# A change to a kernel

A Trainium2 kernel in raw Bass. Each change is traced through the code before it is run; then its result is given, and at the end why.

## The inputs

From the reference program:

~~~python
kernel_name = 'mk_seq_postln_d1_jaxref_r8_22b9d2'
_drawn_inputs = setup_inputs
def setup_inputs(seed: int=0):
    np.random.seed(seed)
    _w = jnp.asarray
    def _L0_attn_setup():
        import jax, jax.numpy as jnp
        import numpy as np
        B, S, E, H = (8, 128, 128, 16)
        EPS = 0.001
        key = jax.random.key(seed)
        ks = jax.random.split(key, 5)
        x = jax.random.normal(ks[0], (B, S, E), dtype=jnp.float32)
        Wq = jax.random.normal(ks[1], (E, E), dtype=jnp.float32) * 0.02
        Wk = jax.random.normal(ks[2], (E, E), dtype=jnp.float32) * 0.02
        Wv = jax.random.normal(ks[3], (E, E), dtype=jnp.float32) * 0.02
        rel_table = jax.random.normal(ks[4], (2 * S - 1, H), dtype=jnp.float32) * 0.02
        gamma = jnp.ones((E,), dtype=jnp.float32)
        beta = jnp.zeros((E,), dtype=jnp.float32)
        return {'x': x, 'Wq': Wq, 'Wk': Wk, 'Wv': Wv, 'rel_table': rel_table, 'gamma': gamma, 'beta': beta}
    _L0_attn_in = _L0_attn_setup()
    def _L0_ffn_setup():
        import jax, jax.numpy as jnp
        import numpy as np
        TOP_K = 4
        key = jax.random.key(seed)
        ks = jax.random.split(key, 5)
        B, T, D = (2, 128, 128)
        P, PD = (32, 32)
        return {'x': jax.random.normal(ks[0], (B, T, D), dtype=jnp.float32), 'hasher_w': jax.random.normal(ks[1], (PD, D), dtype=jnp.float32) * 0.03, 'keys': jax.random.normal(ks[2], (P, PD), dtype=jnp.float32) * 0.1, 'values_down': jax.random.normal(ks[3], (P, D, PD), dtype=jnp.float32) * 0.01, 'values_up': jax.random.normal(ks[4], (P, PD, D), dtype=jnp.float32) * 0.01, 'scale': jnp.full((1,), 0.1, dtype=jnp.float32)}
    _L0_ffn_in = _L0_ffn_setup()
    _d = {'L0_attn_x': _L0_attn_in['x'], 'L0_attn_Wq': _L0_attn_in['Wq'], 'L0_attn_Wk': _L0_attn_in['Wk'], 'L0_attn_Wv': _L0_attn_in['Wv'], 'L0_attn_rel_table': _L0_attn_in['rel_table'], 'L0_attn_gamma': _L0_attn_in['gamma'], 'L0_attn_beta': _L0_attn_in['beta'], 'L0_ffn_hasher_w': _L0_ffn_in['hasher_w'], 'L0_ffn_keys': _L0_ffn_in['keys'], 'L0_ffn_values_down': _L0_ffn_in['values_down'], 'L0_ffn_values_up': _L0_ffn_in['values_up'], 'L0_ffn_scale': _L0_ffn_in['scale']}
    _x0 = _d['L0_attn_x']
    _d['L0_attn_x'] = jax.random.normal(jax.random.fold_in(jax.random.key(seed), 1), (4, 512, 128), dtype=_x0.dtype)
    del _x0
    return _d
def setup_inputs(seed=0):
    import zlib
    import numpy as np
    out = dict(_drawn_inputs(seed))
    spreads = {'L0_attn_gamma': (1.0, 0.2), 'L0_attn_beta': (0.0, 0.1)}
    factors = {'L0_attn_Wq': 8.0,
     'L0_attn_Wk': 8.0,
     'L0_ffn_hasher_w': 42.005,
     'L0_ffn_keys': 41.407,
     'L0_ffn_values_down': 44.173,
     'L0_ffn_values_up': 40.714}
    for name, (base, spread) in spreads.items():
        noise = np.random.default_rng([zlib.crc32(name.encode()), seed]).standard_normal(out[name].shape)
        drawn = base * np.exp(spread * noise) if base else spread * noise
        out[name] = jnp.asarray(drawn.astype(out[name].dtype))
    for name, factor in factors.items():
        out[name] = (out[name] * factor).astype(out[name].dtype)
    return out
~~~

## The kernel

This version passes the check below. Parts that the changes do not touch are left out, as marked.

~~~python
import concourse.bass as bass
from concourse import mybir
from contextlib import ExitStack
def bass_postln_attention_product_key_ffn(nc, x, w_q, w_k, w_v, rel_table, gamma, beta,
                                          hasher_w, keys, values_down, values_up, ffn_scale, out):
    F32, BF16 = mybir.dt.float32, mybir.dt.bfloat16
    ALU, ACT, AX = mybir.AluOpType, mybir.ActivationFunctionType, mybir.AxisListType
    B, S, E = x.shape
    H = rel_table.shape[1]
    D = E // H
    P = 128
    C = S // P
# ... lines 13 to 15 left out
    NE, PD = keys.shape
    NJ = P // PD
    FJ = NE // NJ
# ... lines 19 to 23 left out
    SCORE_SCALE = float(E) ** -0.5
    LEAD = 7
    EARLY = (LEAD - 1) * C
    HPB = S // H
    LAST = rel_table.shape[0] - 1
    NWIN = S
    TILE = 32
    EPS_ATTENTION, EPS_LN = 1e-3, 1e-5
    FILLER, MARK = -3.0e38, 3.0e38
    def constant_from(h):
        return min(max(-(-(LAST - S + HPB + HPB * h) // HPB), 0), H)
    CG = sum(constant_from((g + 1) * J - 1) == 0 for g in range(G))
    assert B % 2 == 0 and CG == G - 2
    assert all(S - 1 - HPB * g * J + (C - 1) * P // H + HPB * constant_from((g + 1) * J - 1) < NWIN
               for g in range(CG, G)) and NWIN - P >= LAST and constant_from(H - 1) < H
    ctx = ExitStack()
    with ctx:
        def sb(name, shape, dt=F32):
            return ctx.enter_context(nc.sbuf_tensor(name, shape, dt))
# ... lines 43 to 46 left out
        ident, ident_bf = sb("ident", [P, P]), sb("ident_bf", [P, P], BF16)
        minus_half = sb("minus_half", [P, C])
        wq_sb, wk_sb, wv_sb = sb("wq_sb", [P, E]), sb("wk_sb", [P, E]), sb("wv_sb", [P, E])
        gamma_sb, beta_sb = sb("gamma_sb", [P, E]), sb("beta_sb", [P, E])
        hasher_sb, keys_sb, keys_t = sb("hasher_sb", [PD, E]), sb("keys_sb", [NE, PD]), sb("keys_t", [PD, NE])
        sim_w = sb("sim_w", [P, NE])
        down_sb = sb("down_sb", [P, NE, PD])
        up_sb = sb("up_sb", [P, FJ, E])
# ... lines 55 to 57 left out
        x_sb = sb("x_sb", [P, B, C, E])
        x_t = sb("x_t", [P, 2, S])
        parts = sb("parts", [P, B, 2, PARTS, S], BF16)
        resid = sb("resid", [P, 2, 2, S])
        v_all = sb("v_all", [P, C, H, B, D])
        v_cur = sb("v_cur", [P, C, H, TILE])
        q_stack, k_stack = sb("q_stack", [P, H, S], BF16), sb("k_stack", [P, H, S], BF16)
# ... lines 65 to 68 left out
        probs = sb("probs", [P, 2, J, S])
        o_sb = sb("o_sb", [P, S])
        rsum = sb("rsum", [P, C, J, 2])
        attn = sb("attn", [P, C, E])
        bias_t = sb("bias_t", [P, 2, S])
        bias_v = sb("bias_v", [P, C, H, B, D])
        z = sb("z", [P, C, E])
        stats, mv = sb("stats", [P, C, 6]), sb("mv", [P, C, 2])
# ... lines 77 to 83 stand in the diff
        wsum, winv = sb("wsum", [P, C]), sb("winv", [P, C])
        w_tok, w_res = sb("w_tok", [P, C, NE]), sb("w_res", [P, C, NE])
        w_parts, w_t = sb("w_parts", [P, C, PARTS, NE], BF16), sb("w_t", [PARTS * NE, S], BF16)
        spread = sb("spread", [PARTS * NE, FJ, NJ, PD], BF16)
        w_rows = sb("w_rows", [P, FJ, S])
        tanh_sb = sb("tanh_sb", [P, 3, S])
        hid = sb("hid", [P, FJ, S])
        y, y_out = sb("y", [P, C, E]), sb("y_out", [P, C, E])
        st_ps = pb("st_ps", [P, 3, S])
        sm_ps = pb("sm_ps", [P, 2, S])
        ov_ps = pb("ov_ps", [P, S])
        mi_ps = pb("mi_ps", [P, S])
        si_ps = pb("si_ps", [P, S])
        stack_dram = nc.dram_tensor("stack_dram", [B, 2, H, D * PARTS * PARTS, S], BF16, kind="Internal").ap()
# ... lines 98 to 119 left out
        misc_ready, misc_done, hidden_made = sem("misc_ready"), sem("misc_done"), sem("hidden_made")
        side_ready, side_done = sem("side_ready"), sem("side_done")
        dve_step, pool_step, act_step = sem("dve_step"), sem("pool_step"), sem("act_step")
        spread_made, w_split, w_chain = sem("spread_made"), sem("w_split"), sem("w_chain")
        tail_spread, tail_copied = sem("tail_spread"), sem("tail_copied")
        tail_made, late_step, late_pool = sem("tail_made"), sem("late_step"), sem("late_pool")
        tail_down, tail_normed = sem("tail_down"), sem("tail_normed")
        tail_up, tail_y, half_made = sem("tail_up"), sem("tail_y"), sem("half_made")
        weighed, tail_weighed = sem("weighed"), sem("tail_weighed")
        y_made, y_stored = sem("y_made"), sem("y_stored")
        def maxima_of(t, u, more):
# ... lines 131 to 147 stand in the diff
            return is_misc(n) and n[:4] != "down"
        def is_side(n):
            return n in SIDE
        FIRST, SECOND, EVERY, LAST_ONE, TAIL = ((True, False, True, False), (True, True, True, False), (True,) * 4,
                                                (True, True, False, True), (False, True, False, True))
        KINDS = [FIRST, SECOND] + [EVERY] * (B - 3) + [LAST_ONE, TAIL]
        def here(n, attention, experts, more, late):
            if n in SPREAD and not attention:
                return False
            return (late if n[:2] == "up" else attention if n in OWN else experts) and (more or n != "shift0")
        def jobs_at(kind, u):
            return (SHORT_JOBS if kind == SECOND else TAIL_JOBS if kind == TAIL else JOBS).get(u, ([], []))
        def jobs_of(kind):
            return [n for u in range(U) for half in jobs_at(kind, u) for n in half if here(n, *kind)]
        def job(t, name, counted):
            before = 0 if counted is is_side else 1
            before += sum(counted(n) for kind in KINDS[:t] for n in jobs_of(kind))
            if t == B + 1:
                return before + 1
            names = jobs_of(KINDS[t])
            return before + sum(counted(n) for n in names[:names.index(name) + 1])
        def shift_job(t, g, counted):
            if g:
                return job(t, f"shift{g}", counted)
            return 1 if is0(t) else job(t - 1, "shift0", counted)
        FIRST_HALF, SECOND_HALF = range(C // 2), range(C // 2, C)
# ... lines 174 to 176 left out
        def hidden_count(f, j):
            return f * FJ + (TAIL_DOWN.index(j) if f == B - 1 else j) + 1
# ... lines 179 to 182 left out
        def tail_y_bank(c, width=S // 2):
            first = c % 2 * P
            return (si_ps[:, first:first + width] if c < C // 2 else st_ps[:, 0, first:first + width])
        def tail_bank(j):
            return [ov_ps[:, :], mi_ps[:, :], sm_ps[:, 0, :], sm_ps[:, 1, :]][j % 4]
        def score_bank(k):
            return 1 if k == U * J - 1 else k % 3
        def scores_since(k):
            return next(n for n in range(1, 5) if score_bank((k - n) % (U * J)) == score_bank(k))
        DVE_STEPS = ["astats", "amv", "bstats", "bmv", "top", "taken", "marked", "wexp", "wsum", "winv", "w"]
        LATE_STEPS = ["cstats", "cmv"]
# ... lines 194 to 200 stand in the diff
        POOL_TAIL, LATE_POOL_TAIL = ["aeps", "apow", "beps", "bpow", "sdiff"], ["ceps", "cpow"]
        def pool_at(f, name):
            if name in LATE_POOL:
                if f < B - 2:
                    return f * len(LATE_POOL) + (LATE_POOL.index(name) + 1)
                return (B - 2) * len(LATE_POOL) + (f - (B - 2)) * len(LATE_POOL_TAIL) + (LATE_POOL_TAIL.index(name) + 1)
            return f * len(POOL_STEPS) + ((POOL_TAIL if f == B - 1 else POOL_STEPS).index(name) + 1)
        ACT_TAIL = ["tanh0", "sexp"] + [f"tanh{j}" for j in TAIL_DOWN[1:]]
        def act_at(f, name):
            return f * len(ACT_STEPS) + ((ACT_TAIL if f == B - 1 else ACT_STEPS).index(name) + 1)
        def prep_banks(b):
            return [(st_ps[:, 0, :], st_ps[:, 1, :], st_ps[:, 2, :]), (ov_ps[:, :], mi_ps[:, :], si_ps[:, :])][b % 2]
# ... lines 213 to 223 left out
        def half_of(rows, half):
            return rows[half * (S // 2):(half + 1) * (S // 2)].rearrange("(c p) e -> p c e", p=P)
        block = ctx.enter_context(nc.Block())
        @block.sync
        def _(sp):
# ... lines 229 to 236 left out
            def load_shift(t, g):
                sp.wait_ge(misc_done, shift_job(t, g, is_kept))
# ... lines 239 to 246 left out
            sp.dma_start(beta_sb[:], bass.AP(beta.tensor, 0, [[0, P], [1, E]])).then_inc(beta_loaded, 16)
# ... lines 248 to 272 left out
            sp.dma_start(gamma_sb[:], bass.AP(gamma.tensor, 0, [[0, P], [1, E]])).then_inc(rows_loaded, 16)
# ... lines 274 to 276 left out
            sp.dma_start(up_sb[:], values_up.rearrange("(j n) p d -> (n p) j d", j=FJ)).then_inc(experts_loaded, 16)
            def round_(t, attention, experts, more, late):
                if attention:
                    if not is0(t):
                        load_slice(t, G - 1)
                    load_shift(t, 1)
                    for b in [1] if t == 0 else range(2, B) if t == 1 else []:
                        sp.wait_ge(parts_written[b], 2 * PARTS * 16)
                    if more:
                        load_slice(t + 1, 0)
# ... lines 287 to 298 stand in the diff
                if attention and more:
                    load_slice(t + 1, 2)
                    load_shift(t + 1, 0)
            def store(f):
                sp.wait_ge(y_made, f + 1)
                apart(sp)
                sp.dma_start(out[f].rearrange("(c p) e -> p c e", p=P), y_out[:]).then_inc(y_stored, 16)
            rounds(sp, round_)
            store(B - 2)
# ... lines 308 to 312 left out
        def _(pool):
            def split_shift(t, g):
                n, m = t * G + g, neg_max[:, g % 2, :]
                pool.wait_ge(max_ready, n * (J * C) + J * C)
                if not (is0(t) and g == 0):
                    pool.wait_ge(misc_ready, shift_job(t, g - 1, is_misc) if g else shift_job(t - 1, G - 1, is_misc))
# ... lines 319 to 334 left out
            def norm(f, k, eps, dst, src, centre=True):
                made, done = (late_step, late_pool) if k == "c" else (dve_step, pool_step)
                m, v, scale = (late_mv, late_veps, late_rstd) if k == "c" else (mv, veps, rstd)
                pool.wait_ge(made, dve_at(f, k + "mv"))
                apart(pool)
                nc.gpsimd.tensor_scalar(v[:], m[:, :, 1], eps, None, ALU.add).then_inc(done, 1)
                if centre:
                    nc.gpsimd.tensor_tensor(dst, src, m[:, :, 0:1].to_broadcast([P, C, E]), ALU.subtract) \
                        .then_inc(done, 1)
                pool.wait_ge(done, pool_at(f, k + "eps"))
                nc.gpsimd.tensor_tensor(scale[:], v[:], minus_half[:], ALU.pow).then_inc(done, 1)
                if centre:
                    pool.wait_ge(done, pool_at(f, k + "pow"))
                    return nc.gpsimd.tensor_tensor(dst, dst, scale[:].unsqueeze(2).to_broadcast([P, C, E]), ALU.mult)
            def weigh(f, t, j):
                pool.wait_ge(hidden_made, hidden_count(f, j))
                if t < B:
                    pool.wait_ge(side_done, job(t, f"w{j}", is_side))
# ... lines 353 to 355 left out
            def split_weights(f):
                pool.wait_ge(dve_step, dve_at(f, "w"))
                if f:
                    pool.wait_ge(side_ready, job(f, "wt", is_side))
# ... lines 360 to 372 left out
            nc.gpsimd.memset(ident[:], 0.0).then_inc(consts_made, 1)
            pool.wait_ge(consts_made, 1)
            nc.gpsimd.affine_select(out=ident[:], in_=ident[:], compare_op=ALU.not_equal, fill=1.0, base=0,
# ... lines 376 to 382 left out
            nc.gpsimd.memset(sim[:, :, NE:], FILLER)
# ... lines 384 to 386 left out
            nc.gpsimd.tensor_copy(ident_bf[:], ident[:]).then_inc(consts_made, 1)
# ... lines 388 to 394 left out
            for b in range(B):
                pool.wait_ge(prep_mm, 4 * b + 1)
                nc.gpsimd.tensor_tensor(x_sb[:, b], x_sb[:, b], beta_sb[:].unsqueeze(1).to_broadcast([P, C, E]),
# ... lines 398 to 407 left out
            for i in range(PARTS):
                rows = slice(i * NE, (i + 1) * NE)
# ... lines 410 to 412 left out
                nc.gpsimd.tensor_copy(spread[rows], ident[rows, rows].rearrange("r (j n) -> r j n", j=FJ).unsqueeze(3)
                                      .to_broadcast([NE, FJ, NJ, PD])).then_inc(spread_made, 1)
            pool.wait_ge(spread_made, PARTS)
            def round_(t, attention, experts, more, late):
                f = t - 1
                if attention and not is0(t):
                    fetch_values(t, G - 1)
                if experts and attention:
                    pool.wait_ge(misc_done, job(t, f"o{PAIRS - 1}", is_kept))
                    nc.gpsimd.tensor_tensor(z[:].rearrange("p c (h d) -> p c h d", d=D),
                                            attn[:].rearrange("p c (h d) -> p c h d", d=D),
                                            bias_v[:, :, :, f, :], ALU.add).then_inc(pool_step, 1)
                if attention:
                    split_shift(t, 1)
                if experts:
                    norm(f, "a", EPS_ATTENTION, z[:], z[:]).then_inc(pool_step, 1)
                    pool.wait_ge(pool_step, pool_at(f, "ascale"))
                    nc.gpsimd.tensor_tensor(z[:], z[:], gamma_sb[:].unsqueeze(1).to_broadcast([P, C, E]),
# ... lines 431 to 443 stand in the diff
                    pool.wait_ge(dve_step, dve_at(f, "top"))
                    nc.gpsimd.tensor_tensor(sdiff[:], sim[:, :, 0:NE], top[:, :, 0:1].to_broadcast([P, C, NE]),
                                            ALU.subtract).then_inc(pool_step, 1)
                if attention:
                    if more:
                        fetch_values(t + 1, 1)
# ... lines 450 to 455 stand in the diff
                    if more:
                        fetch_values(t + 1, 2)
                        split_shift(t + 1, 0)
                    if experts:
                        for j in range(FJ // 2, FJ):
                            weigh(f, t, j)
            def late_norm(f):
                pool.wait_ge(y_stored, f * 16 + 1)
                norm(f, "c", EPS_LN, y_out[:], y[:]).then_inc(y_made, 1)
            rounds(pool, round_)
            f = B - 1
            norm(f, "a", EPS_ATTENTION, None, None, centre=False)
            norm(f, "b", EPS_LN, None, None, centre=False)
            norm(f - 1, "c", EPS_LN, None, None, centre=False)
            pool.wait_ge(dve_step, dve_at(f, "top"))
            nc.gpsimd.tensor_tensor(sdiff[:], sim[:, :, 0:NE], top[:, :, 0:1].to_broadcast([P, C, NE]),
                                    ALU.subtract).then_inc(pool_step, 1)
# ... lines 473 to 475 left out
            norm(f, "c", EPS_LN, None, None, centre=False)
            pool.wait_ge(late_pool, pool_at(f, "cpow"))
            pool.wait_ge(y_stored, f * 16 + 1)
            for c in SECOND_HALF:
# ... lines 480 to 483 left out
        def _(act):
            def copy(dst, src, scale=1.0):
                return nc.scalar.activation(dst, src, ACT.Copy, scale=scale)
            def middle_parts(b):
                for a in range(2):
                    act.wait_ge(*((last_resid, a + 1) if b == B - 1 else (resid_made, 2 * b + a + 1)))
                    copy(parts[:, b, a, 1, :], resid[:, b % 2, a]).then_inc(mid_made if b else first_mid, 1)
            for b in range(B):
                turned, q_made, k_made = prep_banks(b)
                act.wait_ge(prep_mm, 4 * b + 1)
                copy(x_t[:, b % 2, :], turned).then_inc(prep_copied, 1)
                if b >= 2:
                    middle_parts(b - 1)
                for a, made in enumerate((q_made, k_made)):
                    act.wait_ge(prep_mm, 4 * b + 2 + a)
                    copy(parts[:, b, a, 0, :], made).then_inc(prep_copied, 1)
                    if b == B - 1:
                        act.wait_ge(low_made, split_count(b - 2, a))
                        copy(resid[:, 1, a], made).then_inc(last_copied, 1)
# ... lines 503 to 505 left out
                copy(v_all[:, :, :, b, :].rearrange("p c h d -> p (c h) d"),
                     turned.rearrange("p (n d) -> p n d", d=D)).then_inc(prep_copied, 1)
            act.wait_ge(table_mm, 1)
            copy(rel_t[:], st_ps[:, 0, :]).then_inc(table_copied, 1)
            act.wait_ge(table_mm, 2)
            copy(keys_t[:], st_ps[0:PD, 1, 0:NE]).then_inc(table_copied, 1)
            act.wait_ge(table_mm, 3)
            copy(sim_w[:], st_ps[:, 2, 0:NE]).then_inc(table_copied, 1)
            middle_parts(B - 1)
            def bias_copy(g):
# ... lines 516 to 521 left out
                copy(turned[:, 0:n, :], made)
                copy(turned[:, n:, :], made[:, n - 1:n, :].to_broadcast([P, H - n, HPB])).then_inc(bias_copied, 1)
            def bias_keep(g):
                act.wait_ge(bias_turned, g - CG + 1)
                copy(bias_v[:, :, g * J:(g + 1) * J].rearrange("p c j b d -> p c (j b d)"),
                     bias_banks(g)[1].rearrange("p (c n) -> p c n", c=C)).then_inc(bias_kept, 1)
            def bias_spread():
                act.wait_ge(bias_mm, 1)
                n = CG * J * B * D
                copy(bias_v[:, :, 0:CG * J].rearrange("p c h b d -> p c (h b d)"),
                     st_ps[:, 2, 0:n].unsqueeze(1).to_broadcast([P, C, n])).then_inc(bias_kept, 1)
            def shift_copy(t, g):
                act.wait_ge(misc_ready, shift_job(t, g, is_misc))
                if not (is0(t) and g == 0):
                    act.wait_ge(shift_loaded[(g - 1) % G], 16 * (t if g == 0 else t + 1))
                copy(shift_rows[:, :], mi_bf[0:PARTS * J * C, 0:P]).then_inc(misc_done, 1)
            mi_bf, si_bf = mi_ps[:, :].bitcast(BF16), si_ps[:, :].bitcast(BF16)
# ... lines 539 to 547 left out
            copy(half_scale[:], scale_sb[:], 0.5).then_inc(table_copied, 1)
# ... lines 549 to 553 left out
                nc.scalar.activation(probs[:, u % 2, j, :], st_ps[:, score_bank(u * J + j), :], ACT.Exp,
                                     scale=SCORE_SCALE).then_inc(probs_ready, 1)
            def o_copy(t, n, in_round):
                act.wait_ge(pv_done, t * U + 2 * C * (n + 1))
                if not (is0(t) and n == 0):
                    name = f"o{(n - 1) % PAIRS}"
                    act.wait_ge(*((side_ready, job(in_round, name, is_side)) if is_side(name) else
                                  (misc_ready, job(in_round, name, is_misc))))
                copy(o_sb[:], ov_ps[:]).then_inc(o_copied, 1)
# ... lines 563 to 574 stand in the diff
                    copy(w_t[:], si_bf[0:PARTS * NE, 0:S]).then_inc(side_done, 1)
                elif name in SPREAD:
                    j = int(name[1:])
                    act.wait_ge(side_ready, job(t, name, is_side))
                    if t > 1:
                        act.wait_ge(weighed, hidden_count(f - 1, j))
                    copy(w_rows[:, j], si_ps[:]).then_inc(side_done, 1)
                else:
                    act.wait_ge(misc_ready, job(t, name, is_misc))
                    j = int(name[4:])
                    nc.scalar.activation(tanh_sb[:, j % 3, :], mi_ps[:], ACT.Tanh, scale=0.5).then_inc(act_step, 1)
            def round_(t, attention, experts, more, late):
                def copies(half):
                    for name in half:
                        if name.startswith("shift") and here(name, attention, experts, more, late):
                            shift_copy(*((t, int(name[5:])) if name != "shift0" else (t + 1, 0)))
                        elif name in ("x1t", "sim", "wt") + SPREAD or name.startswith("down"):
                            if here(name, attention, experts, more, late):
                                expert_copy(t, name)
                for u in range(U):
                    before, behind = jobs_at((attention, experts, more, late), u)
                    if attention:
# ... lines 597 to 600 left out
                    if u == 2 * C and attention:
                        o_copy(t, 0, t)
                    copies(before)
                    if u == 8 and experts:
                        act.wait_ge(pool_step, pool_at(t - 1, "sdiff"))
                        nc.scalar.activation(sexp[:], sdiff[:], ACT.Exp).then_inc(act_step, 1)
                    if attention:
# ... lines 608 to 614 left out
            act.wait_ge(side_ready, job(B - 1, "o0", is_side))
            copy(o_sb[:], ov_ps[:]).then_inc(o_copied, 1)
            expert_copy(B, "x1t")
            expert_copy(B, "sim")
            tail_gate(0)
            act.wait_ge(pool_step, pool_at(B - 1, "sdiff"))
            nc.scalar.activation(sexp[:], sdiff[:], ACT.Exp).then_inc(act_step, 1)
# ... lines 622 to 627 left out
            expert_copy(B, "wt")
            tail_gate(6)
            for n, j in enumerate(TAIL_POOL):
                act.wait_ge(tail_spread, j + 1)
                copy(w_rows[:, j], tail_bank(j)).then_inc(tail_copied, 1)
# ... lines 633 to 636 left out
        def _(dve):
# ... lines 638 to 662 left out
            def attend(t, n, in_round):
                name = f"o{n}"
                if is_side(name):
                    dve.wait_ge(side_ready, job(in_round, name, is_side))
                else:
                    dve.wait_ge(misc_ready, job(in_round, name, is_misc))
                bank, done = (si_ps, side_done) if is_side(name) else (mi_ps, misc_done)
                o = bank[:].rearrange("p (c j k w) -> p c j k w", c=C, j=J, k=2)
# ... lines 671 to 678 left out
            def add_bias(f, part):
                heads = slice(part.start // D, part.stop // D)
                dve.wait_ge(side_done if part.start == 0 else misc_done,
                            job(f, "o0", is_side) if part.start == 0 else job(f + 1, f"o{PAIRS - 1}", is_kept))
                nc.vector.tensor_tensor(z[:, :, part].rearrange("p c (h d) -> p c h d", d=D),
                                        attn[:, :, part].rearrange("p c (h d) -> p c h d", d=D),
                                        bias_v[:, :, heads, f, :], ALU.add).then_inc(tail_made, 1)
            def norm_buffers(k):
                return (late_stats, late_mv, late_step) if k == "c" else (stats, mv, dve_step)
# ... lines 688 to 704 left out
            def flat(a):
                return a[:].rearrange("p c n -> p (c n)")
            def hidden(t, j):
                dve.wait_ge(act_step, act_at(t - 1, f"tanh{j}"))
                nc.vector.scalar_tensor_tensor(out=hid[:, j], in0=tanh_sb[:, j % 3, :], scalar=1.0, in1=mi_ps[:],
                                               op0=ALU.add, op1=ALU.mult).then_inc(hidden_made, 1)
            def find_top(f):
                for c in range(C):
                    i = nc.vector.max(top[:, c, :], sim[:, c, 0:NE])
# ... lines 714 to 716 left out
            def mark(f, chunks):
                after(f, "taken")
                for c in chunks:
                    i = nc.vector.match_replace(marked[:, c, :], taken[:, c, :], sim[:, c, :], MARK)
                if c == C - 1:
                    step(i)
            def weights_of_marked(f):
                after(f, "marked")
                dve.wait_ge(act_step, act_at(f, "sexp"))
                step(nc.vector.scalar_tensor_tensor(out=wexp[:], in0=marked[:, :, 0:NE], scalar=MARK, in1=sexp[:],
# ... lines 727 to 729 left out
            def share(f):
# ... lines 731 to 733 left out
                step(nc.vector.scalar_tensor_tensor(out=w_tok[:], in0=wexp[:], scalar=half_scale[:, 0:1],
                                                    in1=winv[:].unsqueeze(2).to_broadcast([P, C, NE]),
                                                    op0=ALU.mult, op1=ALU.mult))
            def expert_steps(t, u, s, attention, late):
                f = t - 1
                at = (u, s)
                if at == (1, 0):
                    attend(f, PAIRS - 1, t)
                elif at == (1, 3):
                    dve.wait_ge(pool_step, pool_at(f, "bias"))
                    stats_of(f, "a", z, FIRST_HALF)
                elif at == (2, 0):
# ... lines 746 to 775 stand in the diff
                stats_of(f, "c", y, chunks)
            def round_(t, attention, experts, more, late):
                for u in range(U):
                    maxima = maxima_of(t, u, more) if attention else []
# ... lines 780 to 795 stand in the diff
            rounds(dve, round_)
            def weigh(j):
                dve.wait_ge(hidden_made, hidden_count(B - 1, j))
                dve.wait_ge(tail_spread, j + 1)
                nc.vector.tensor_tensor(hid[:, j], hid[:, j], tail_bank(j), ALU.mult).then_inc(tail_weighed, 1)
            def tail_hidden(j):
                dve.wait_ge(act_step, act_at(B - 1, f"tanh{j}"))
                nc.vector.scalar_tensor_tensor(out=hid[:, j], in0=tail_tanh(j), scalar=1.0, in1=tail_down_bank(j),
# ... lines 804 to 806 left out
            add_bias(f, slice(E // 2, E))
# ... lines 808 to 811 left out
            for c in range(C):
                i = nc.vector.scalar_tensor_tensor(out=z[:, c, :], in0=z[:, c, :], scalar=mv[:, c, 0:1], in1=gamma_sb[:],
# ... lines 814 to 816 left out
            dve.wait_ge(pool_step, pool_at(f, "apow"))
            for c in range(C):
                i = nc.vector.scalar_tensor_tensor(out=z[:, c, :], in0=z[:, c, :], scalar=rstd[:, c:c + 1],
                                                   in1=x_sb[:, f, c, :], op0=ALU.mult, op1=ALU.add)
            i.then_inc(tail_made, 1)
            dve.wait_ge(tail_made, 4)
            stats_of(f, "b", z)
            mv_of(f, "b")
            late_y(f - 1, B)
# ... lines 826 to 835 stand in the diff
            share(f)
            tail_hidden(0)
            tail_hidden(1)
            tail_hidden(2)
            tail_hidden(3)
            tail_hidden(7)
            tail_hidden(4)
            weigh(0)
# ... lines 844 to 850 left out
            dve.wait_ge(late_pool, pool_at(f - 1, "cpow"))
            dve.wait_ge(y_stored, (f - 1) * 16 + 1)
            for c in range(C):
                i = nc.vector.tensor_scalar(y_out[:, c, :], y[:, c, :], late_mv[:, c, 0:1], late_rstd[:, c:c + 1],
                                            ALU.subtract, ALU.mult)
            i.then_inc(y_made, 1)
            dve.wait_ge(y_made, B - 1)
            for half, chunks in enumerate((FIRST_HALF, SECOND_HALF)):
# ... lines 859 to 865 stand in the diff
                    i = nc.vector.bn_stats(late_stats[:, c, :], y[:, c, :])
                i.then_inc(tail_y, 1)
                dve.wait_ge(tail_y, 2 * half + 2)
                for c in chunks:
                    i = nc.vector.bn_aggr(late_mv[:, c, :], late_stats[:, c, :])
            i.then_inc(late_step, 2)
            dve.wait_ge(late_pool, pool_at(f, "cpow"))
            dve.wait_ge(y_stored, f * 16 + 1)
            for c in FIRST_HALF:
# ... lines 875 to 878 left out
        def _(pe):
            mi_bf, si_bf = mi_ps[:, :].bitcast(BF16), si_ps[:, :].bitcast(BF16)
            pitch = rel_t[:, :].ap[0][0]
            def prep(b):
# ... lines 883 to 889 left out
                for c in range(C):
                    i = nc.tensor.transpose(turned[:, c * P:(c + 1) * P], x_sb[:, b, c, :], ident[:])
# ... lines 892 to 942 left out
            def turn(dst, src, idn):
                return nc.tensor.transpose(dst, src, idn)
            def up(f, j, in_round):
                if j == 0:
                    count = job(in_round, f"up{FJ - 1}", is_side) - 1
                    if count > 0:
                        pe.wait_ge(side_done, count)
                pe.wait_ge(weighed, hidden_count(f, j))
                for c in range(C):
                    i = nc.tensor.matmul(si_ps[:, c * P:(c + 1) * P], hid[:, j, c * P:(c + 1) * P], up_sb[:, j, :],
                                         start=(j == 0 and c == 0), stop=(j == FJ - 1), skip_group_check=True)
                if j == FJ - 1:
                    i.then_inc(side_ready, 1)
            def tail_up_part(j, c):
                return nc.tensor.matmul(tail_y_bank(c, P), hid[:, j, c * P:(c + 1) * P], up_sb[:, j, :],
                                        start=(j == 0 and c % 2 == 0), stop=(j == FJ - 1), skip_group_check=True)
            def tail_up_ready(j):
                if j in TAIL_VECTOR:
                    pe.wait_ge(tail_weighed, TAIL_VECTOR.index(j) + 1)
                else:
                    pe.wait_ge(weighed, (B - 1) * FJ + TAIL_POOL.index(j) + 1)
# ... lines 964 to 967 left out
            def misc(t, name, kind):
                f = t - 1
                if name.startswith("up"):
                    up(t - 2, int(name[2:]), t)
                    return
                bank, ready = (si_ps, side_ready) if is_side(name) else (mi_ps, misc_ready)
                if is_side(name):
                    count = job(t, name, is_side) - 1
                    if count > 0:
                        pe.wait_ge(side_done, count)
                else:
                    count = job(t, name, is_kept)
                    pe.wait_ge(misc_done, count - 1 if is_kept(name) else count)
                    names = [n for n in jobs_of(kind) if is_misc(n)]
# ... lines 982 to 984 left out
                if name.startswith("o"):
                    n = int(name[1:])
                    pe.wait_ge(o_copied, (f if n == PAIRS - 1 else t) * PAIRS + n + 1)
                    for c in range(C):
                        i = turn(bank[:, c * P:(c + 1) * P], o_sb[:, c * P:(c + 1) * P], ident[:])
                elif name.startswith("shift"):
                    g = int(name[5:])
                    pe.wait_ge(shift_split, (t + 1 if g == 0 else t) * G + g + 1)
                    i = turn(mi_bf[:, 0:P], shift_parts[:].rearrange("p i n -> p (i n)"), ident_bf[:])
                elif name == "x1t":
                    if t < B:
                        pe.wait_ge(pool_step, pool_at(f, "bscale"))
# ... lines 997 to 1005 stand in the diff
                elif name == "wt":
                    pe.wait_ge(w_split, f + 1)
                    pe.wait_ge(spread_made, PARTS)
                    for c in range(C):
                        i = turn(si_bf[0:PARTS * NE, c * P:(c + 1) * P], w_parts[:, c].rearrange("p i n -> p (i n)"),
                                 ident_bf[:])
                elif name in SPREAD:
                    pe.wait_ge(side_done, job(t, "wt", is_side))
                    i = spread_weights(bank[:, :], int(name[1:]))
                else:
# ... lines 1016 to 1018 left out
                    i = nc.tensor.matmul(mi_ps[:], down_sb[:, j * NJ:(j + 1) * NJ, :], x1_t[:],
                                         start=True, stop=True)
                i.then_inc(ready, 1)
            def spread_weights(bank, j):
                return nc.tensor.matmul(bank, spread[:, j].rearrange("r n p -> r (n p)"), w_t[:], start=True, stop=True)
# ... lines 1024 to 1034 left out
            for n in range(NWIN // P):
                i = turn(st_ps[:, 0, n * P:(n + 1) * P], rel_win[:, n, :], ident[:])
# ... lines 1037 to 1039 left out
            turn(st_ps[0:PD, 1, 0:NE], keys_sb[:], ident[0:NE, 0:NE]).then_inc(table_mm, 1)
            early_maxima(1)
            pe.wait_ge(table_copied, 2)
            nc.tensor.matmul(st_ps[:, 2, 0:NE], hasher_sb[:], keys_t[:], start=True, stop=True).then_inc(table_mm, 1)
# ... lines 1044 to 1050 left out
            def bias_turn(g):
                pe.wait_ge(bias_copied, g - CG + 1)
                pe.wait_ge(bias_kept, g - CG + 1) if g == CG else pe.wait_ge(bias_copied, 2)
                for c in range(C):
                    i = turn(bias_banks(g)[1][:, c * P:(c + 1) * P], bias_t[:, g % 2, c * P:(c + 1) * P], ident[:])
                i.then_inc(bias_turned, 1)
            for g in range(CG, G):
# ... lines 1058 to 1060 left out
                for kc in range(C):
                    for j in range(J):
                        h = g * J + j
                        window = bass.AP(rel_t, S - 1 - HPB * h + (P // H) * kc, [[pitch, P], [HPB, n], [-1, HPB]])
# ... lines 1065 to 1069 left out
                if g == CG:
# ... lines 1071 to 1074 left out
                    turn(mi_bf[:, 0:P], shift_parts[:].rearrange("p i n -> p (i n)"), ident_bf[:]) \
                        .then_inc(misc_ready, 1)
# ... lines 1077 to 1082 left out
            def round_(t, attention, experts, more, late):
                kind = (attention, experts, more, late)
# ... lines 1085 to 1088 left out
                for u in range(U):
                    before, behind = jobs_at(kind, u)
                    todo = maxima_of(t, u, more) if attention else []
# ... lines 1092 to 1094 left out
                    def score(*heads):
                        for j in heads:
                            if attention:
                                scores(t, u, j)
                    spread = not any(here(n, *kind) and n[:2] in ("do", "up") for n in jobs_at(kind, u - 1)[1])
# ... lines 1100 to 1103 left out
                    if u and attention:
                        values(t, u - 1)
                    elif u == 0 and experts:
# ... lines 1107 to 1113 left out
            def keep_running(bank, n):
                for _ in range(n):
                    nc.tensor.matmul(bank, ident_bf[:], k_stack[:, 0, :], start=True, stop=True)
            def tail_spreading(j):
                spread_weights(tail_bank(j), j).then_inc(tail_spread, 1)
            def tail_first_layer(j):
                nc.tensor.matmul(tail_down_bank(j), down_sb[:, j * NJ:(j + 1) * NJ, :], x1_t[:],
# ... lines 1121 to 1123 left out
            pe.wait_ge(hidden_made, hidden_count(f - 1, FJ - 1))
            pe.wait_ge(o_copied, B * PAIRS)
            for c in range(C):
                i = turn(mi_ps[:, c * P:(c + 1) * P], o_sb[:, c * P:(c + 1) * P], ident[:])
            i.then_inc(misc_ready, 1)
            for j in range(FJ):
                up(f - 1, j, B)
            keep_running(st_ps[:, 0, :], 8)
            misc(B, "x1t", TAIL)
            keep_running(st_ps[:, 0, :], 3)
            misc(B, "sim", TAIL)
# ... lines 1135 to 1144 left out
            misc(B, "wt", TAIL)
            pe.wait_ge(hidden_made, hidden_count(f, 2))
            tail_first_layer(6)
            pe.wait_ge(side_done, job(B, "wt", is_side))
# ... lines 1149 to 1164 left out
            for j in range(FJ - CHUNKED, FJ):
                tail_up_ready(j)
            for chunks in (FIRST_HALF, SECOND_HALF):
                for j in range(FJ - CHUNKED, FJ):
# ... lines 1169 to 1188 left out
~~~

## The check

Each version is built for the chip and then run in the instruction-level simulator with its race detector on. The run must end, and the outputs must be finite and agree with the reference within bounds. A version can fail by a data race, a semaphore race, a deadlock, NaN or inf, wrong values, a read of memory that it has not written, or a refusal by the build. The simulator fills memory that was never written with NaN and refuses most reads of bytes that still belong to an earlier tile.

## Change 1, to the kernel above

~~~diff
--- before.py
+++ after.py
@@ -77,7 +77,7 @@
         late_stats, late_mv = sb("late_stats", [P, C, 6]), sb("late_mv", [P, C, 2])
         late_veps, late_rstd = sb("late_veps", [P, C]), sb("late_rstd", [P, C])
         veps, rstd = sb("veps", [P, C]), sb("rstd", [P, C])
-        x1, x1_t = sb("x1", [P, C, E]), sb("x1_t", [P, S])
+        x1, x1_t = sb("x1", [P, 2, C, E]), sb("x1_t", [P, S])
         sim, top, taken = sb("sim", [P, C, NE + 8 - TOPK]), sb("top", [P, C, 8]), sb("taken", [P, C, 8])
         sdiff, sexp = sb("sdiff", [P, C, NE]), sb("sexp", [P, C, NE])
         marked, wexp = sb("marked", [P, C, NE + 8 - TOPK]), sb("wexp", [P, C, NE])
@@ -131,17 +131,19 @@
             if t == 0 and u < C:
                 return [divmod(k, C) for k in range(EARLY + u * (C + 1), EARLY + (u + 1) * (C + 1))]
             return [(u + LEAD, c) for c in range(C) if more or u + LEAD < U]
-        JOBS = {0: (["up0", "up1"], ["o1"]), 1: (["up2", "up3"], []), 2: (["shift1", "up4"], ["up5"]),
-                3: (["up6"], ["up7"]), 4: ([], []), 5: ([], ["x1t"]),
-                6: (["shift2", "sim"], ["down0"]), 7: ([], ["down1"]), 8: ([], ["o0", "down2"]),
-                9: (["shift3"], ["down3"]), 10: ([], ["wt", "down4"]), 11: (["w0"], ["down5", "w1"]),
-                12: (["w2"], ["down6", "w3"]), 13: (["w4"], ["down7", "w5"]), 14: (["shift0", "w6"], []),
-                15: ([], ["w7"])}
-        SHORT_JOBS = {**JOBS, 5: ([], []), 6: (["x1t", "shift2"], ["sim", "down0"])}
+        JOBS = {0: (["up0"], ["o1"]), 1: (["up1"], []), 2: (["shift1"], ["up2"]), 3: (["up3"], []), 4: (["up4"], []),
+                5: (["up5"], ["x1t"]), 6: (["shift2", "up6"], ["sim"]), 7: (["up7"], ["down0"]), 8: ([], ["down1"]),
+                9: (["shift3"], ["down2"]), 10: (["o0"], ["down3"]), 11: (["wt"], ["down4"]), 12: (["w0"], ["down5", "w1"]),
+                13: (["w2"], ["down6", "w3"]), 14: (["shift0", "w4"], ["down7", "w5"]), 15: (["w6"], ["w7"])}
+        SHORT_JOBS = {**JOBS, 5: ([], []), 6: (["x1t", "shift2"], ["sim"])}
         TAIL_JOBS = {0: (["o1"], [f"up{j}" for j in range(FJ)]), 5: ([], ["x1t"]), 6: (["sim"], []), 11: ([], ["wt"])}
         OWN = ("shift0", "shift1", "shift2", "shift3", "o0")
         SPREAD = tuple(f"w{j}" for j in range(FJ))
-        SIDE = ("x1t", "sim", "o0", "wt", f"up{FJ - 1}") + SPREAD
+        SIDE = ("o0", "wt", f"up{FJ - 1}") + SPREAD
+        STATS_B, TOP, LATE_Y = (4, 0), (7, 1), (9, 2)
+        def after_at(at, n=1):
+            k = at[0] * C + at[1] + n
+            return k // C, k % C
         def is_misc(n):
             return n[:2] != "up" and n not in SIDE
         def is_kept(n):
@@ -194,7 +196,7 @@
         POOL_STEPS = ["bias", "aeps", "acentre", "apow", "ascale", "gamma", "resid", "beps", "bcentre", "bpow",
                       "bscale", "sdiff"]
         LATE_POOL = ["ceps", "ccentre", "cpow"]
-        ACT_STEPS = ["tanh0", "tanh1", "sexp"] + [f"tanh{j}" for j in range(2, FJ)]
+        ACT_STEPS = ["tanh0", "sexp"] + [f"tanh{j}" for j in range(1, FJ)]
         def dve_at(f, name):
             names = LATE_STEPS if name in LATE_STEPS else DVE_STEPS
             return f * len(names) + (names.index(name) + 1)
@@ -287,12 +289,12 @@
                     load_shift(t, 2)
                     if is0(t):
                         write_parts(2, slice(0, H), parts_written[2])
-                if late:
-                    store(t - 2)
                 if attention and more:
                     load_slice(t + 1, 1)
                 if attention:
                     load_shift(t, 3)
+                if late:
+                    store(t - 2)
                 if is0(t):
                     for b in range(3, B):
                         write_parts(b, slice(0, H), parts_written[b])
@@ -431,13 +433,9 @@
                                             ALU.mult).then_inc(pool_step, 1)
                     pool.wait_ge(pool_step, pool_at(f, "gamma"))
                     nc.gpsimd.tensor_tensor(z[:], z[:], x_sb[:, f], ALU.add).then_inc(pool_step, 1)
-                    if late:
-                        pool.wait_ge(side_done, job(t, f"up{FJ - 1}", is_side))
-                    norm(f, "b", EPS_LN, x1[:], z[:]).then_inc(pool_step, 1)
+                    norm(f, "b", EPS_LN, x1[:, f % 2], z[:]).then_inc(pool_step, 1)
                 if attention:
                     split_shift(t, 2)
-                    if late:
-                        late_norm(t - 2)
                     if more:
                         fetch_values(t + 1, 0)
                 if experts:
@@ -450,6 +448,8 @@
                     split_shift(t, 3)
                 if experts:
                     split_weights(f)
+                    if late:
+                        late_norm(t - 2)
                     for j in range(FJ // 2):
                         weigh(f, t, j)
                 if attention:
@@ -563,12 +563,12 @@
             def expert_copy(t, name):
                 f = t - 1
                 if name == "x1t":
-                    act.wait_ge(side_ready, job(t, name, is_side))
-                    copy(x1_t[:], si_ps[:]).then_inc(side_done, 1)
+                    act.wait_ge(misc_ready, job(t, name, is_misc))
+                    copy(x1_t[:], mi_ps[:]).then_inc(misc_done, 1)
                     return
                 if name == "sim":
-                    act.wait_ge(side_ready, job(t, name, is_side))
-                    copy(sim[:, :, 0:NE], si_ps[:, 0:C * NE].rearrange("p (c n) -> p c n", c=C)).then_inc(side_done, 1)
+                    act.wait_ge(misc_ready, job(t, name, is_misc))
+                    copy(sim[:, :, 0:NE], mi_ps[:, 0:C * NE].rearrange("p (c n) -> p c n", c=C)).then_inc(misc_done, 1)
                     return
                 if name == "wt":
                     act.wait_ge(side_ready, job(t, name, is_side))
@@ -746,30 +746,32 @@
                     stats_of(f, "a", z, SECOND_HALF)
                 elif at == (2, 1):
                     mv_of(f, "a")
-                elif at == ((3, 1) if late else (4, 2)):
+                elif at == (STATS_B if late else (4, 2)):
                     dve.wait_ge(pool_step, pool_at(f, "resid"))
                     stats_of(f, "b", z, FIRST_HALF)
-                elif at == ((3, 2) if late else (4, 3)):
+                elif at == (after_at(STATS_B) if late else (4, 3)):
                     stats_of(f, "b", z, SECOND_HALF)
-                elif at == ((3, 3) if late else (5, 0)):
+                elif at == (after_at(STATS_B, 2) if late else (5, 0)):
                     mv_of(f, "b")
-                elif at == ((6, 3) if late else (7, 0)):
-                    dve.wait_ge(side_done, job(t, "sim", is_side))
+                elif at == TOP:
+                    dve.wait_ge(misc_done, job(t, "sim", is_kept))
                     apart(dve)
                     find_top(f)
-                elif at == (7, 1):
+                elif at == after_at(TOP):
                     mark(f, FIRST_HALF)
-                elif at == (7, 2):
+                elif at == after_at(TOP, 2):
                     mark(f, SECOND_HALF)
-                elif at == (8, 2):
+                elif at == (8, 3):
                     weights_of_marked(f)
-                elif at == (8, 3):
+                elif at == (9, 1):
                     share(f)
+                if s == 0 and 8 <= u < 8 + FJ:
+                    hidden(t, u - 8)
                 if s == 0 and 7 <= u < 7 + FJ:
                     hidden(t, u - 7)
             def late_y(f, in_round):
                 dve.wait_ge(side_ready, job(in_round, f"up{FJ - 1}", is_side))
-                nc.vector.scalar_tensor_tensor(out=flat(y), in0=flat(x1), scalar=2.0, in1=si_ps[:],
+                nc.vector.scalar_tensor_tensor(out=flat(y), in0=x1[:, f % 2].rearrange("p c e -> p (c e)"), scalar=2.0, in1=si_ps[:],
                                                op0=ALU.mult, op1=ALU.add).then_inc(side_done, 1)
             def late_stats_of(f, in_round, chunks=range(C)):
                 dve.wait_ge(side_done, job(in_round, f"up{FJ - 1}", is_side))
@@ -780,16 +782,18 @@
                     for s in range(C):
                         for pos_c in maxima[s:s + 1] if s < C - 1 else maxima[s:]:
                             maximum(t, *pos_c)
-                        if attention and (u, s) == (10, 1):
+                        if attention and (u, s) == (11, 1):
                             attend(t, 0, t)
                             if not more:
                                 add_bias(t, slice(0, E // 2))
                         if late and attention:
-                            if (u, s) == (4, 0):
+                            if (u, s) == LATE_Y:
                                 late_y(t - 2, t)
-                            elif (u, s) in ((4, 1), (4, 2)):
-                                late_stats_of(t - 2, t, FIRST_HALF if s == 1 else SECOND_HALF)
-                            elif (u, s) == (4, 3):
+                            elif (u, s) == after_at(LATE_Y):
+                                late_stats_of(t - 2, t, FIRST_HALF)
+                            elif (u, s) == after_at(LATE_Y, 2):
+                                late_stats_of(t - 2, t, SECOND_HALF)
+                            elif (u, s) == after_at(LATE_Y, 3):
                                 mv_of(t - 2, "c")
                         if experts:
                             expert_steps(t, u, s, attention, late)
@@ -826,10 +830,10 @@
             late_stats_of(f - 1, B)
             dve.wait_ge(pool_step, pool_at(f, "bpow"))
             for c in range(C):
-                nc.vector.tensor_scalar(x1[:, c, :], z[:, c, :], mv[:, c, 0:1], rstd[:, c:c + 1],
+                nc.vector.tensor_scalar(x1[:, f % 2, c, :], z[:, c, :], mv[:, c, 0:1], rstd[:, c:c + 1],
                                         ALU.subtract, ALU.mult).then_inc(tail_normed, 1)
             mv_of(f - 1, "c")
-            dve.wait_ge(side_done, job(B, "sim", is_side))
+            dve.wait_ge(misc_done, job(B, "sim", is_kept))
             find_top(f)
             mark(f, range(C))
             weights_of_marked(f)
@@ -859,7 +863,7 @@
                 dve.wait_ge(tail_up, half + 1)
                 part = slice(half * (C // 2), (half + 1) * (C // 2))
                 nc.vector.scalar_tensor_tensor(out=y[:, part].rearrange("p c e -> p (c e)"),
-                                               in0=x1[:, part].rearrange("p c e -> p (c e)"), scalar=2.0,
+                                               in0=x1[:, f % 2, part].rearrange("p c e -> p (c e)"), scalar=2.0,
                                                in1=tail_y_bank(part.start), op0=ALU.mult, op1=ALU.add).then_inc(tail_y, 1)
                 dve.wait_ge(tail_y, 2 * half + 1)
                 for c in chunks:
@@ -997,9 +1001,9 @@
                     for c in range(C):
                         if t == B:
                             pe.wait_ge(tail_normed, c + 1)
-                        i = turn(bank[:, c * P:(c + 1) * P], x1[:, c, :], ident[:])
+                        i = turn(bank[:, c * P:(c + 1) * P], x1[:, f % 2, c, :], ident[:])
                 elif name == "sim":
-                    pe.wait_ge(side_done, job(t, "x1t", is_side))
+                    pe.wait_ge(misc_done, job(t, "x1t", is_kept))
                     for c in range(C):
                         i = nc.tensor.matmul(bank[:, c * NE:(c + 1) * NE], x1_t[:, c * P:(c + 1) * P], sim_w[:],
                                              start=True, stop=True)
~~~

### Trace

1. Hunks in order.
   - `x1` becomes `[P, 2, C, E]`.
   - `JOBS` and `SHORT_JOBS` are rescheduled. `x1t` and `sim` leave `SIDE`, so they move from `si_ps` to `mi_ps` and from `side_*` to `misc_*`. `STATS_B`, `TOP`, `LATE_Y` and `after_at` are new.
   - `ACT_STEPS` becomes tanh0, sexp, tanh1 and so on.
   - On sync, `store(t - 2)` moves after `load_shift(t, 3)`.
   - On Pool, the `up7` wait before the b norm goes, the norm writes `x1[:, f % 2]`, and `late_norm` moves after `split_weights`.
   - The ACT `x1t` and `sim` copies read `mi_ps`.
   - On DVE, expert steps get new slots and `hidden(t, u - 8)` is added. `late_y` indexes `x1` by parity, and `attend(t, 0, t)` goes to (11, 1).
   - The tail uses of `x1` and the PE `x1t`/`sim` sources and waits follow suit.

2. Sizes. B=4, S=512, E=128, H=16, P=128, C=4, D=8, NE=32, PD=32, so NJ=4 and FJ=8. The four shifts and 16 job slots fit G=4, J=4, U=16. `x1` grows by 4·128·4 = 2048 bytes per partition. The full total cannot be formed because many `sb` lines are left out.

3. Does the second half of `x1` cover the removed `up7` wait? In round t the norm writes half (t-1)%2, and `late_y(t - 2, t)` reads half t%2, which is the other one. The next writer of that half is the norm of round t+1. It waits `dve_at(t, "bmv")`, issued on DVE after `late_y` at (9, 2) of round t. `late_stats_of` at (9, 3) also waits on the completion of `late_y` through `side_done`, ahead of that step. The half is therefore free when it is rewritten.

4. Names for the moved bank. PE takes `bank, ready` from `is_side(name)`. With `x1t` and `sim` out of `SIDE`, both go to `mi_ps` and `misc_ready`. ACT waits `misc_ready` and increments `misc_done`, and `find_top` waits `misc_done` through `is_kept`. PE's `sim` waits `misc_done` for `x1t`. Names and counts agree.

5. ACT order. `down0` stands behind u=7, so tanh0 comes in `copies(behind)` of u=7. At u=8 `sexp` is issued after `copies(before)`, and tanh1 comes in that unit's behind half. The order tanh0, sexp, tanh1 matches the new `ACT_STEPS`.

6. The `hidden` calls. The added lines are `if s == 0 and 8 <= u < 8 + FJ: hidden(t, u - 8)`. The lines `if s == 0 and 7 <= u < 7 + FJ: hidden(t, u - 7)` stay as unchanged context, so both execute. By hand:
   - u=7 issues hidden 0.
   - u=8 issues hidden 0, then hidden 1.
   - u=9 issues hidden 1, then hidden 2.
   - u=14 issues hidden 6, then hidden 7.
   - u=15 issues hidden 7.

   Each call adds 1 to `hidden_made`, so a round adds 16, while `hidden_count` is `f * FJ + j + 1`, which allows 8.

7. First trip, t=1 (kind SECOND), u=7, s=0. DVE issues `maximum` for entry (7, 0), then `hidden(1, 0)`, which waits `act_at(0, "tanh0")` = 1. `maximum` for (7, 1) stands behind that on the in-order DVE queue. tanh0 needs `misc_ready` for `down0`, which the new `JOBS` puts in the behind half of unit 7. Before the change `down0` stood behind unit 6, one unit ahead of this call.

8. Can PE reach `down0` while DVE waits? Unit 7 has four maxima, `(u + LEAD, c)` for c = 0..3, since 14 < 16. They go to `sm_ps`, which has two banks. Entry (7, 2) reuses the bank of (7, 0), which DVE has drained. Entry (7, 3) reuses the bank of (7, 1), whose `maximum` is queued behind the blocked `hidden`. If PE issues all four maxima before the behind jobs, it waits on DVE, DVE waits on tanh0, ACT waits on `down0`, and `down0` waits behind PE's stalled instruction. That is a closed cycle.

9. Where the behind jobs stand. The lines of PE `round_` that issue `todo` and `behind` are partly left out. The printed `spread` line tests `jobs_at(kind, u - 1)[1]` for "do" or "up" names, treating the previous unit's behind jobs as work immediately ahead of this unit's scores. That fits behind jobs at the end of a unit, after its maxima, but it does not prove the position.

10. If PE did reach `down0` first, what follows? The first `hidden(1, 0)` lifts `hidden_made` to 1. At u=8 the repeated `hidden(1, 0)` waits only on tanh0, already met, and reads `mi_ps` while PE's `down1` may write it. Nothing printed orders that read before `down1`, unless PE again waits for maxima (8, 1). In that case `hidden(1, 1)` at the same s=0 waits for tanh1 behind that PE wait, and the cycle returns one unit later. The repeats also make `hidden_made` run ahead: after u=8 it is 3, the value that admits `weigh` for j=2 before hid 2 exists. The Trainium skill's page on PSUM also makes a TensorE write beside a VectorE read of one bank and quadrant a collision, not an arbitrated access.

11. Remaining places. `TOP` at (7, 1) follows `sim` behind u=6, a unit earlier. `late_y` at (9, 2) follows `up7`, now before u=7, and `o0` follows both on `si_ps`. `attend` at (11, 1) follows `o0`, before u=10. Each of these keeps a lag of at least part of a unit after its producer. Only the retained `hidden(t, u - 7)` lost its lag.

12. Weighing. The doubled `hidden` calls are certain to execute in the first expert round. With behind jobs after a unit's four maxima and two `sm_ps` banks, DVE at (7, 0) and PE before `down0` wait on each other, and the run stops before any doubled access. If the left-out PE lines place `down0` before the last maximum, the first fault is the `mi_ps` race of step 10. The deadlock is the likelier first failure, with the data race next.

Verdict before the run: it deadlocks (chance of passing: 3 in 100).

### Result

The version deadlocked.

~~~text
DeadlockException: Deadlock detected!
simulate(): machine quiescent with 11 timeline(s) still parked — deadlock:
  Core 0: DVE waits for ACT, ACT waits for PE, PE waits for DVE.
  Core 0: DVE is stuck at I-1907 (TensorScalarPtr, kernel.py:709): act_step (Sem161) is 0 and must be >= 1. ACT I-1038 (Activation, kernel.py:585) would add 1, but ACT is stuck at it; 35 more instructions would add to it.
  Core 0: ACT is stuck at I-1038 (Activation, kernel.py:585): misc_ready (Sem154) is 10 and must be >= 11. PE I-3324 (Matmult, kernel.py:1023) would add 1, but comes 2 instructions after I-3321, where PE is stuck; 41 more instructions would add to it.
  Core 0: PE is stuck at I-3321 (Matmult, kernel.py:920): max_ready (Sem147) is 121 and must be >= 122. DVE I-1909 (TensorReduce, kernel.py:659) would add 1, but comes 1 instruction after I-1907, where DVE is stuck; 134 more instructions would add to it.
  Core 0: PL is stuck at I-391 (TensorTensor, kernel.py:443): dve_step (Sem159) is 4 and must be >= 5. DVE I-1915 (Max, kernel.py:713) wou
~~~

## Trying a fix

Steps 6 to 8 found it: the retained `hidden(t, u - 7)` is DVE's I-1907, awaiting `act_step` 1; ACT's I-1038 awaits `misc_ready` 11; PE's I-3321 awaits `max_ready` 122, while DVE has completed 121. Only the added `hidden(t, u - 8)` fits the new `JOBS`, so the old call goes.

~~~diff
--- before.py
+++ after.py
@@ -768,6 +768,4 @@
                 if s == 0 and 8 <= u < 8 + FJ:
                     hidden(t, u - 8)
-                if s == 0 and 7 <= u < 7 + FJ:
-                    hidden(t, u - 7)
             def late_y(f, in_round):
                 dve.wait_ge(side_ready, job(in_round, f"up{FJ - 1}", is_side))
~~~

Each `hidden` now runs one unit after its `down` job, and a round adds exactly 8 to `hidden_made`. The patch adds no count and no space. The remaining risk is a hidden cycle: `wt` stands before unit 11, while `attend` at (11, 1) frees `si_ps` after two maxima of that unit. Left-out PE lines likely issue those maxima first, since `shift3` already leans on DVE's (9, 0). Chance of passing: 85 in 100.

The patched version passed the check.

The pass confirms that without the retained call the queues drain, and that the feared cycle between `wt` and `attend` does not arise; the forecast's reading of the PE order and of `shift3` guessed at left-out lines. The patch cures the fault, adds no wait and gives up no part of the new schedule. Keeping the old call instead would need the added call removed and the `down` jobs moved earlier, which would undo part of it. The patched version was not run on a chip.

## Why change 1 failed

The deciding rule, from code and message, is that a wait at the head of an in-order queue must not need, directly or through other queues, work that stands behind it on that same queue. Before the change `down0` stood behind unit 6, so PE issued it before unit 7's maxima. The Trainium skill's page on debugging hangs names unsatisfiable semaphore waits as a cause of hangs, so a chip would hang too.

The trace in hindsight. Step 8 decided it, with steps 6 and 7. False words: step 7 "entry (7, 0)", and the like labels in steps 8 and 10; `(u + LEAD, c)` gives (14, c) at u=7 and (15, 1) for "(8, 1)". The cycle is unaffected.

Step 9 leaned on left-out PE lines; the message settles it, since the `down0` matmul comes after the stalled instruction. The semaphore's value confirms that PE stood at the unit's fourth maximum, waiting for the second.

Step 10's early `weigh` and `mi_ps` race were not reached, and its "Nothing printed orders" rests partly on left-out `misc` lines. Its count of 3 after u=8 is right, but its claim that this admits `weigh` for j=2 before hid 2 exists is false. Pool issues `split_weights(f)` ahead of every `weigh` of that round, and it waits for `share` at (9, 1), which stands behind `hidden(1, 2)` at (9, 0) on DVE. The patched version lacks the repeated calls, so they cannot make its count run ahead or read `mi_ps` again. Step 12's "certain to execute" is false too: DVE stopped at the first `hidden` call, so no repeated call ran.

To carry over. When a patch reschedules a producer one unit later and adds the consumer at its new slot, check that the old consumer call is gone, and trace whether its wait stands ahead of work on that queue which the producer's engine still awaits.
